# A change to a kernel

A Trainium2 kernel in raw Bass for eight cores. Each change is traced through the code before it is run; then its result is given, and at the end why.

## The inputs

The reference program's inputs, by name, type and shape, before any split over the cores:

~~~text
x: float32 [8, 128, 256]
ctx_2048: float32 [8, 128, 256]
mask_BxS2_bk0: bool [8, 128]
g_xattn: float32 [2]
g_ffn: float32 [2]
L0_ffn_gate_w: float32 [256, 8]
L0_ffn_gate_b: float32 [8]
L0_ffn_w1: float32 [8, 256, 1024]
L0_ffn_b1: float32 [8, 1024]
L0_ffn_w2: float32 [8, 1024, 256]
L0_ffn_b2: float32 [8, 256]
L1_ffn_gate_w: float32 [64, 256]
L1_ffn_experts_w1: float32 [64, 176, 256]
L1_ffn_experts_w2: float32 [64, 256, 176]
L1_ffn_shared_gate_up: float32 [704, 256]
L1_ffn_shared_down: float32 [256, 352]
~~~

## The kernel

This version passes the check below. Parts that the changes do not touch are left out, as marked.

~~~python
import math
import concourse.bass as bass
from concourse import mybir
from contextlib import ExitStack
F32 = mybir.dt.float32
F32R = mybir.dt.float32r
U8 = mybir.dt.uint8
ALU = mybir.AluOpType
ACT = mybir.ActivationFunctionType
AX_X = mybir.AxisListType.X
CORES = 8
P = 128
B, S, D = 8, 128, 256
KD = D // P
E0, F0, TOP0 = 8, 1024, 2
E1, I1, TOP1, SH1 = 64, 176, 6, 352
EPS = 1e-5
NEG = -1e30
LEAST_MAX, LEAST_SUM = -1e29, 1e-30
UNIT = 512
CHUNKS = UNIT // P
PER_EXPERT0 = F0 // UNIT
FIRST1 = E0 * PER_EXPERT0
UNITS = FIRST1 + E1 * I1 // UNIT
UP, DOWN = KD * UNIT, CHUNKS * D
HALVES = slice(0, CHUNKS // 2), slice(CHUNKS // 2, CHUNKS)
REP = P // E1
SH_CHUNKS = -(-SH1 // P)
SH_PAD = SH_CHUNKS * P
SH_UP, SH_DOWN = KD * 2 * SH_PAD, SH_CHUNKS * D
PAIR_SLOTS, SPLIT_SLOTS, HID_SLOTS = 12, 6, 3
X_T, CTX_T, X, MASK = 0, D, 2 * D, 3 * D
GAINS = MASK + S // 4
CTX = GAINS + 4
GATE0 = CTX + D
GATE_B = GATE0 + KD * E0
B1 = GATE_B + E0
GATE1 = B1 + FIRST1 * CHUNKS
PACK = GATE1 + KD * E1
WARM_START, WARM_SCORE0, WARM_SOFTMAX0, WARM_NORM2 = 8, 2, 5, 2
ROUTE_STEP, TURN_STEP, B2_STEP = 1, 4, 6
CATCH_UP, LEAD = 7, 2
def split_by(v):
    if v >= FIRST1:
        return v + LEAD
    return max(1, v) if v <= CATCH_UP else v + 1
def split_in(v):
    return range(split_by(v), min(split_by(v + 1), FIRST1 if v < FIRST1 else UNITS))
def place(v):
    return v if v < FIRST1 else v + 1
SHARED_PLACE = FIRST1
def ups_through(v):
    return v + 1 if v < FIRST1 else v + 3
def flamingo_kernel(nc, pack, b2, w_first, w_pairs, w_last, w_sh_up, w_sh_down, out):
    with ExitStack() as stack:
        def sb(name, shape, dt=F32):
            return stack.enter_context(nc.sbuf_tensor(name, shape, dt))
        def sem(name):
            return stack.enter_context(nc.semaphore(name))
        packed = sb("packed", [P, PACK])
        x_in_t = packed[:, X_T:CTX_T].rearrange("p (k s) -> p k s", k=KD)
        ctx_t = packed[:, CTX_T:X].rearrange("p (k m) -> p k m", k=KD)
        mask_sb = packed[:, MASK:GAINS].bitcast(U8)
        ctx_tg = sb("ctx_tg", [P, KD, S])
        ctx_sb = packed[:, CTX:GATE0]
        gate_sb = [packed[:, GATE0:GATE_B].rearrange("p (k e) -> p k e", k=KD),
                   packed[:, GATE1:PACK].rearrange("p (k e) -> p k e", k=KD)]
        gate_b = packed[:, GATE_B:B1]
        gains = packed[:, GAINS:CTX]
        b2_sb = sb("b2_sb", [E0, D])
        xs = packed[:, X:MASK]
        xn = sb("xn", [P, D])
        xr_t = sb("xr_t", [P, KD, S])
        rstd_on_all = sb("rstd_on_all", [P, S])
# ... lines 75 to 79 left out
        ctx_c = sb("ctx_c", [P, D])
        ctx_low = sb("ctx_low", [P, 1])
        xc_t = sb("xc_t", [P, KD, S])
        xt = sb("xt", [P, KD, S])
        tanh_g = sb("tanh_g", [P, 4])
        ident = sb("ident", [P, P])
        mean_of = sb("mean_of", [P, P])
        minus_half = sb("minus_half", [P, 1])
        stats = sb("stats", [P, 9])
        mean_var = sb("mean_var", [P, 2])
        mean0 = sb("mean0", [P, 1])
        rstd = sb("rstd", [P, 1])
        masked = sb("masked", [P, S])
        zeros = nc.const_aps.tensor(0.0, (P, P), F32)
        probs = sb("probs", [P, S])
        probs_t = sb("probs_t", [P, S])
        score_scale = sb("score_scale", [P, 1])
        minus_scale = sb("minus_scale", [P, 1])
        row_max = sb("row_max", [P, 1])
        neg_max = sb("neg_max", [P, 1])
        row_sum = sb("row_sum", [P, 1])
        row_inv = sb("row_inv", [P, 1])
        row_gain = sb("row_gain", [P, 1])
        row_gate = sb("row_gate", [P, 1])
        minus_mean = sb("minus_mean", [P, 1])
        score1 = sb("score1", [P, KD, D])
        logits = sb("logits", [P, E0])
        shifted = sb("shifted", [P, E0])
# ... lines 108 to 125 left out
        def bank(name):
            return stack.enter_context(nc.psum_tensor(name, [P, 512], F32))
        ps_up = [bank(f"ps_up{i}") for i in range(3)]
        ps_o = [bank(f"ps_o{i}") for i in range(2)]
        ps_a, ps_b, ps_m = bank("ps_a"), bank("ps_b"), bank("ps_m")
        ps_turn = [ps_a, ps_b]
        first_in, second_in, third_in, gate1_in, b2_in, sh_up_in, sh_down_in, stored = (
            sem(n) for n in ("first_in", "second_in", "third_in", "gate1_in", "b2_in", "sh_up_in", "sh_down_in", "stored"))
        first_up_in = sem("first_up_in")
        pair_in = [sem(f"pair_in{s}") for s in range(PAIR_SLOTS)]
        const_ready, vec, gains_ready = (sem(n) for n in ("const_ready", "vec", "gains_ready"))
        mean_done, xc_ready, var_ready, rstd_ready, xt_ready, sums_ready = (
            sem(n) for n in ("mean_done", "xc_ready", "var_ready", "rstd_ready", "xt_ready", "sums_ready"))
        xn_ready = [sem(f"xn_ready{k}") for k in range(KD)]
        x_ready, x_turned, x_kept, mean_spread, rstd_spread = (
            sem(n) for n in ("x_ready", "x_turned", "x_kept", "mean_spread", "rstd_spread"))
        x_low_ready, gate_ready, act_scaled = (
            sem(n) for n in ("x_low_ready", "gate_ready", "act_scaled"))
        ctx_mean_done, ctx_low_ready, ctx_c_ready, read0_mean, normal_ready = (
            sem(n) for n in ("ctx_mean_done", "ctx_low_ready", "ctx_c_ready", "read0_mean", "normal_ready"))
        score0_done, max_ready, scales_ready, probs_ready, probs_turned, probs_t_ready, read0_done = (
            sem(n) for n in ("score0_done", "max_ready", "scales_ready", "probs_ready", "probs_turned", "probs_t_ready", "read0_done"))
        score1_done, score1_ready, read1_done = (sem(n) for n in ("score1_done", "score1_ready", "read1_done"))
        logits_done, shifted_ready, expo_ready = (sem(n) for n in ("logits_done", "shifted_ready", "expo_ready"))
        comb_ready, comb_turned, comb0_t_ready, comb1_t_ready, b2_done = (
# ... lines 151 to 155 left out
        def up_of(v):
            return weights_sb[:, (v - 1) % PAIR_SLOTS, 0:UP].rearrange("p (k f) -> p k f", k=KD)
        def down_of(v):
            return weights_sb[:, v % PAIR_SLOTS, UP:UP + DOWN]
        block = stack.enter_context(nc.Block())
        @block.sync
        def _(sp):
            def load_pair(v):
                if v >= PAIR_SLOTS - 1:
                    sp.wait_ge(up_done, ups_through(v - PAIR_SLOTS + 1))
                if v >= PAIR_SLOTS:
                    sp.wait_ge(w_lo, v - PAIR_SLOTS + 1)
                if v < UNITS - 1:
                    sp.dma_start(weights_sb[:, v % PAIR_SLOTS], w_pairs[v]).then_inc(pair_in[v % PAIR_SLOTS], 16)
                else:
                    sp.dma_start(down_of(v), w_last).then_inc(pair_in[v % PAIR_SLOTS], 16)
            sp.dma_start(packed[:, X_T:CTX_T], pack[:, X_T:CTX_T]).then_inc(first_in, 16)
            sp.dma_start(packed[:, CTX:GATE1], pack[:, CTX:GATE1]).then_inc(third_in, 16)
            sp.dma_start(up_of(0).rearrange("p k f -> p (k f)"), w_first).then_inc(first_up_in, 16)
            for v in range(FIRST1):
                load_pair(v)
            sp.dma_start(packed[:, GATE1:PACK], pack[:, GATE1:PACK]).then_inc(gate1_in, 16)
            sp.dma_start(sh_up_sb[:].rearrange("p k f -> p (k f)"), w_sh_up).then_inc(sh_up_in, 16)
            sp.dma_start(sh_down_sb[:], w_sh_down).then_inc(sh_down_in, 16)
            for v in range(FIRST1, UNITS):
                load_pair(v)
            sp.wait_ge(x_final, 1)
            sp.dma_start(out, xs).then_inc(stored, 16)
            sp.wait_ge(stored, 16)
        @block.gpsimd
        def _(pool):
            def root(n):
                pool.wait_ge(var_ready, n + 1)
                pool.tensor_tensor(rstd[:], mean_var[:, 1:2], minus_half[:], ALU.pow).then_inc(rstd_ready, 1)
            pool.memset(ident[:], 0.0).then_inc(const_ready, 1)
            pool.wait_ge(const_ready, 1)
            pool.affine_select(out=ident[:], in_=ident[:], compare_op=ALU.not_equal, fill=1.0, base=0,
                               pattern=[[-1, P]], channel_multiplier=1).then_inc(const_ready, 1)
            pool.memset(mean_of[:], 1.0 / D).then_inc(const_ready, 1)
            pool.memset(minus_half[:], -0.5).then_inc(const_ready, 1)
            pool.memset(base_e[:], math.e).then_inc(const_ready, 1)
            pool.wait_ge(const_ready, 5)
            root(0)
            pool.wait_ge(rstd_ready, 1)
            pool.tensor_scalar(minus_scale[:], rstd[:], -float(D) ** -0.5, None, ALU.mult).then_inc(scales_ready, 1)
            pool.tensor_scalar(score_scale[:], rstd[:], float(D) ** -0.5, None, ALU.mult).then_inc(scales_ready, 1)
            root(1)
            pool.wait_ge(shifted_ready, 1)
            pool.tensor_tensor(pext[0][:, 0:E0], base_e[:], shifted[:], ALU.pow).then_inc(expo_ready, 1)
            root(2)
            root(3)
        @block.tensor
        def _(pe):
            def keep_warm(times):
                for _ in range(times):
                    nc.tensor.matmul(ps_up[2][:, 0:P], zeros, zeros, start=True, stop=True)
            def spread_deviation(n):
                pe.wait_ge(rstd_ready, n + 1)
                nc.tensor.transpose(ps_b[:, 0:S], rstd[:].broadcast_to([P, P]), ident[:]).then_inc(rstd_spread, 1)
            def first_use(layer, k):
                pe.wait_ge(xt_ready, KD * layer + k + 1)
            def free_bank(task):
                if task - 3 == SHARED_PLACE + 1:
                    pe.wait_ge(scaled, 1)
                elif task >= 3:
                    pe.wait_ge(act_done, task - 2 if task - 3 <= SHARED_PLACE else task - 3)
                return ps_up[task % 3]
            def up(v):
                task = ups_through(v) - 1
                dst = free_bank(task)
                if v == 0:
                    pe.wait_ge(first_up_in, 16)
                else:
                    pe.wait_ge(pair_in[(v - 1) % PAIR_SLOTS], 16 * ((v - 1) // PAIR_SLOTS + 1))
                for c in range(CHUNKS):
                    for k in range(KD):
                        if v == 0 and c == 0:
                            pe.wait_ge(x_kept, k + 1)
                        if v == 1 and c == 0:
                            first_use(0, k)
                        m = nc.tensor.matmul(dst[:, c * S:(c + 1) * S], up_of(v)[:, k, c * P:(c + 1) * P],
                                             (xr_t if v == 0 else xt)[:, k, :], start=k == 0, stop=k == KD - 1)
                    if v == 0 and c == 1:
                        spread_deviation(1)
                m.then_inc(up_done, 1)
            def up_shared_part(part):
                pe.wait_ge(sh_up_in, 16)
                dst = free_bank(SHARED_PLACE + part)
                for c in range(SH_CHUNKS):
                    for k in range(KD):
                        first = part * SH_PAD + c * P
                        m = nc.tensor.matmul(dst[:, c * S:(c + 1) * S], sh_up_sb[:, k, first:first + P],
                                             xc_t[:, k, :], start=k == 0, stop=k == KD - 1)
                m.then_inc(up_done, 1)
            def down_together(at, v, dst, start, stop):
                pe.wait_ge(w_lo, v + 1)
                pe.wait_ge(hid_lo_done, at + 1)
# ... lines 253 to 261 left out
                m.then_inc(down_done, 1)
            def multiply_down(at, chunks, weights, dst, start, stop):
                pe.wait_ge(hid_lo_done, at + 1)
                for c in range(chunks):
                    hi, lo = hid_hi[:, at % HID_SLOTS, c, :], hid_lo[:, at % HID_SLOTS, c, :]
                    cols = slice(c * D, (c + 1) * D)
                    nc.tensor.matmul(dst[:].rearrange("p (h d) -> p h d", h=2), hi, weights[:, :, cols],
                                     start=start and c == 0, stop=False)
                    m = nc.tensor.matmul(dst[:, D:2 * D], lo, weights[:, 0, cols], start=False,
                                         stop=stop and c == chunks - 1)
                m.then_inc(down_done, 1)
            def down0(v):
                expert, part = divmod(v, PER_EXPERT0)
                if part == 0 and expert >= 2:
                    pe.wait_ge(added, expert - 1)
                down_together(v, v, ps_o[expert % 2][:, 0:D], part == 0, part == PER_EXPERT0 - 1)
            def down_shared():
                pe.wait_ge(sh_lo, 1)
                multiply_down(SHARED_PLACE, SH_CHUNKS, sh_split[:], ps_o[0], True, False)
            def down1(v):
                pe.wait_ge(w_lo, v + 1)
                multiply_down(place(v), CHUNKS, split[:, v % SPLIT_SLOTS], ps_o[0], False, v == UNITS - 2)
            def gather_turned(k):
                for h in range(KD):
                    m = nc.tensor.matmul(ps_up[0][:, h * S:(h + 1) * S], score1[:, k, h * P:(h + 1) * P],
                                         ctx_tg[:, k, :], start=False, stop=k == KD - 1 and h == KD - 1)
                return m
            def gate(layer):
                dst = (ps_m[:, 0:E0], ps_o[1][:, D:D + E1])[layer]
                for k in range(KD):
                    m = nc.tensor.matmul(dst, (xt, xc_t)[layer][:, k, :], gate_sb[layer][:, k, :], start=k == 0,
                                         stop=k == KD - 1)
                m.then_inc(logits_done, 1)
            keep_warm(WARM_START)
            pe.wait_ge(const_ready, 3)
            pe.wait_ge(first_in, 16)
            for k in range(KD):
                m = nc.tensor.matmul(ps_a[:, 0:S], mean_of[:], x_in_t[:, k, :], start=k == 0, stop=k == KD - 1)
            m.then_inc(mean_done, 1)
            keep_warm(WARM_SCORE0)
            pe.wait_ge(second_in, 16)
            pe.wait_ge(xc_ready, 1)
            for k in range(KD):
                m = nc.tensor.matmul(ps_o[0][:, 0:S], xc_t[:, k, :], ctx_t[:, k, :], start=k == 0, stop=k == KD - 1)
            m.then_inc(score0_done, 1)
            for k in range(KD):
                m = nc.tensor.matmul(ps_m[:, 0:1], ctx_t[:, k, :], mean_of[:, 0:1], start=k == 0, stop=k == KD - 1)
            m.then_inc(ctx_mean_done, 1)
            keep_warm(WARM_SOFTMAX0)
            pe.wait_ge(probs_ready, 1)
            nc.tensor.transpose(ps_b[:, 0:S], probs[:], ident[:]).then_inc(probs_turned, 1)
            pe.wait_ge(probs_t_ready, 1)
            pe.wait_ge(ctx_c_ready, 1)
            for k in range(KD):
                nc.tensor.matmul((ps_o[1], ps_a)[k][:, 0:P], probs_t[:], ctx_c[:, k * P:(k + 1) * P], start=True,
                                 stop=True).then_inc(read0_done, 1)
            nc.tensor.matmul(ps_m[:, 0:1], probs_t[:], ctx_low[:], start=True, stop=True).then_inc(read0_mean, 1)
            for k in range(KD):
                pe.wait_ge(x_ready, k + 1)
                nc.tensor.transpose(ps_up[k][:, 0:S], xn[:, k * P:(k + 1) * P], ident[:]).then_inc(x_turned, 1)
            up(0)
            up(1)
            gate(0)
            for v in range(2, FIRST1):
                up(v)
                if v == TURN_STEP:
                    pe.wait_ge(comb_ready, 1)
                    nc.tensor.transpose(ps_m[0:E0, 0:S], comb0[:], ident[:]).then_inc(comb_turned, 1)
                if v == B2_STEP:
                    pe.wait_ge(b2_in, 16)
                    pe.wait_ge(comb0_t_ready, 1)
                    nc.tensor.matmul(ps_a[:, 0:D], comb0_t[:], b2_sb[:], start=True, stop=True).then_inc(b2_done, 1)
                down0(v - 2)
            down0(FIRST1 - 2)
            down0(FIRST1 - 1)
            pe.wait_ge(added, E0)
            nc.tensor.matmul(ps_m[:, 0:D], ident[:], xs, start=True, stop=False)
            for h in range(KD):
                nc.tensor.matmul(ps_up[0][:, h * S:(h + 1) * S], xs[:, h * P:(h + 1) * P], ident[:], start=h == 0,
                                 stop=False)
            pe.wait_ge(var_ready, 3)
            nc.tensor.matmul(ps_o[0][:, 0:S], mean_var[:, 0:1].broadcast_to([P, P]), ident[:], start=True, stop=False)
            keep_warm(WARM_NORM2)
            for k in range(KD):
                pe.wait_ge(xn_ready[k], 1)
                nc.tensor.matmul(ps_turn[k][:, 0:D], xn[:, k * P:(k + 1) * P], ctx_sb, start=True, stop=True
                                 ).then_inc(score1_done, 1)
            pe.wait_ge(ctx_tg_ready, 1)
            pe.wait_ge(score1_ready, 1)
            gather_turned(0)
            for k in range(KD):
                pe.wait_ge(sums_ready, k + 1)
                m = nc.tensor.matmul(ps_o[0][:, 0:S], score_sum[:, k:k + 1].broadcast_to([P, P]),
                                     ctx_tg_mean[:, k, :], start=False, stop=k == KD - 1)
            m.then_inc(mean_spread, 1)
            pe.wait_ge(score1_ready, KD)
            gather_turned(1).then_inc(x_turned, 1)
            for k in range(KD):
                m = nc.tensor.matmul(ps_m[:, 0:D], ctx_tg[:, k, :], score1[:, k, :], start=False, stop=k == KD - 1)
            m.then_inc(read1_done, 1)
            pe.wait_ge(xc_ready, 2)
            pe.wait_ge(gate1_in, 16)
            gate(1)
            up_shared_part(0)
# ... lines 366 to 382 left out
        def _(act):
            def upper_weights(v):
                act.wait_ge(pair_in[v % PAIR_SLOTS], 16 * (v // PAIR_SLOTS + 1))
                if v >= SPLIT_SLOTS:
                    act.wait_ge(down_done, place(v - SPLIT_SLOTS) + 1)
                nc.scalar.activation(split[:, v % SPLIT_SLOTS, 0, :], down_of(v), ACT.Copy
                                     ).then_inc(w_hi, 1)
            def upper_shared():
                act.wait_ge(sh_down_in, 16)
                nc.scalar.activation(sh_split[:, 0, :], sh_down_sb[:], ACT.Copy).then_inc(sh_hi, 1)
            def upper_hidden(at, chunks):
                act.wait_ge(scaled, at - SHARED_PLACE + 1)
                act.wait_ge(down_done, at - HID_SLOTS + 1)
                nc.scalar.activation(hid_hi[:, at % HID_SLOTS, 0:chunks, :], hid[:, at % 2, 0:chunks, :], ACT.Copy
                                     ).then_inc(hid_hi_done, 1)
            def gelu(v):
                if v == 0:
                    act.wait_ge(normal_ready, 1)
                act.wait_ge(up_done, ups_through(v))
                if v >= 2:
                    act.wait_ge(hid_lo_done, v - 1)
                for c in range(CHUNKS):
                    col = B1 + v * CHUNKS + c
                    src = act_sb[:, 0, c, :] if v == 0 else ps_up[v % 3][:, c * S:(c + 1) * S]
                    m = nc.scalar.activation(hid[:, v % 2, c, :], src, ACT.Gelu_apprx_tanh, bias=packed[:, col:col + 1])
                m.then_inc(act_done, 1)
            def silu(at, task, chunks):
                act.wait_ge(up_done, task + 1)
                if at >= SHARED_PLACE + 2:
                    act.wait_ge(scaled, at - SHARED_PLACE - 1)
                src = ps_up[task % 3][:, 0:chunks * S]
                if at == SHARED_PLACE:
                    act.wait_ge(gate_ready, 1)
                    src = gate_half[:].rearrange("p c s -> p (c s)")
                nc.scalar.activation(act_sb[:, at % 2, 0:chunks, :].rearrange("p c s -> p (c s)"), src, ACT.Silu
                                     ).then_inc(act_done, 1)
            act.dma_start(packed[:, CTX_T:CTX], pack[:, CTX_T:CTX]).then_inc(second_in, 16)
            act.dma_start(b2_sb[:], b2).then_inc(b2_in, 16)
            nc.scalar.preload_act_table(ACT.Exp)
            act.wait_ge(second_in, 16)
            nc.scalar.activation(tanh_g[:], gains, ACT.Tanh).then_inc(gains_ready, 1)
            act.wait_ge(ctx_mean_done, 1)
            nc.scalar.activation(ctx_low[:], ps_m[:, 0:1], ACT.Copy, scale=-1.0).then_inc(ctx_low_ready, 1)
            act.wait_ge(max_ready, 1)
            act.wait_ge(scales_ready, 2)
            nc.scalar.activation(probs[:], masked[:], ACT.Exp, bias=neg_max[:], scale=score_scale[:]
                                 ).then_inc(probs_ready, 1)
            act.wait_ge(ctx_low_ready, 1)
            act.wait_ge(third_in, 16)
            nc.scalar.activation(ctx_c[:], ctx_sb, ACT.Identity, bias=ctx_low[:]).then_inc(ctx_c_ready, 1)
            act.wait_ge(probs_turned, 1)
            nc.scalar.activation(probs_t[:], ps_b[:, 0:S], ACT.Copy).then_inc(probs_t_ready, 1)
            nc.scalar.preload_act_table(ACT.Gelu_apprx_tanh)
            for k in range(KD):
                act.wait_ge(x_turned, k + 1)
                nc.scalar.activation(xr_t[:, k, :], ps_up[k][:, 0:S], ACT.Copy).then_inc(x_kept, 1)
            upper_weights(0)
            for v in range(FIRST1):
                gelu(v)
                if v == TURN_STEP:
                    act.wait_ge(comb_turned, 1)
                    nc.scalar.activation(comb0_t[:], ps_m[0:E0, 0:S], ACT.Copy).then_inc(comb0_t_ready, 1)
                for u in split_in(v):
                    upper_weights(u)
# ... lines 447 to 449 left out
            act.wait_ge(x_low_ready, 1)
            act.wait_ge(rstd_ready, 3)
            nc.scalar.activation(xn[:, P:D], x_low[:, P:D], ACT.Copy, scale=rstd[:]).then_inc(xn_ready[1], 1)
            for k in range(KD):
                act.wait_ge(score1_done, k + 1)
# ... lines 455 to 457 left out
            for u in range(FIRST1 + 1, FIRST1 + LEAD):
                upper_weights(u)
            act.wait_ge(var_ready, 4)
            nc.scalar.activation(xs, ps_m[:, 0:D], ACT.Copy).then_inc(x_saved, 1)
            act.wait_ge(shifted_ready, 2)
            nc.scalar.activation(pext[1][:, 0:E1], ps_o[1][:, D:D + E1], ACT.Exp, bias=neg_max[:], scale=rstd[:]
# ... lines 464 to 484 left out
        def _(dve):
            count = [0]
            def link(ins):
                count[0] += 1
                ins.then_inc(vec, 1)
                dve.wait_ge(vec, count[0])
            def count_in(ins):
                count[0] += 1
                ins.then_inc(vec, 1)
            def statistics(x):
                link(nc.vector.bn_stats(stats[:, 0:6], x))
                nc.vector.bn_aggr(mean_var[:], stats[:]).then_inc(var_ready, 1)
            def lower_weights(v):
                dve.wait_ge(w_hi, v + 1)
                slot = v % SPLIT_SLOTS
                nc.vector.tensor_tensor(split[:, slot, 1, :], down_of(v),
                                        split[:, slot, 0, :].bitcast(F32), ALU.subtract).then_inc(w_lo, 1)
            def lower_shared():
                dve.wait_ge(sh_hi, 1)
                nc.vector.tensor_tensor(sh_split[:, 1, :], sh_down_sb[:], sh_split[:, 0, :].bitcast(F32),
                                        ALU.subtract).then_inc(sh_lo, 1)
            def lower_hidden(at, chunks):
                slot = at % HID_SLOTS
                nc.vector.tensor_tensor(hid_lo[:, slot, 0:chunks, :], hid[:, at % 2, 0:chunks, :],
                                        hid_hi[:, slot, 0:chunks, :].bitcast(F32), ALU.subtract
                                        ).then_inc(hid_lo_done, 1)
            def split_hidden0(v):
                dve.wait_ge(act_done, v + 1)
                if v >= HID_SLOTS:
                    dve.wait_ge(down_done, v - HID_SLOTS + 1)
                link(nc.vector.tensor_copy(hid_hi[:, v % HID_SLOTS], hid[:, v % 2]))
                lower_hidden(v, CHUNKS)
            def shift0():
                dve.wait_ge(logits_done, 1)
                link(nc.vector.tensor_tensor(logits[:], ps_m[:, 0:E0], gate_b, ALU.add))
                link(nc.vector.tensor_reduce(row_max[:], logits[:], AX_X, ALU.max))
                nc.vector.tensor_scalar(shifted[:], logits[:], row_max[:], None, ALU.subtract
                                        ).then_inc(shifted_ready, 1)
            def shift1():
                dve.wait_ge(logits_done, 2)
                link(nc.vector.tensor_reduce(row_max[:], ps_o[1][:, D:D + E1], AX_X, ALU.max))
                dve.wait_ge(rstd_ready, 4)
                nc.vector.tensor_scalar(neg_max[:], row_max[:], -1.0, rstd[:], ALU.mult, ALU.mult
                                        ).then_inc(shifted_ready, 1)
            def choose(layer):
                n, top = ((E0, TOP0), (E1, TOP1))[layer]
                dve.wait_ge(expo_ready, layer + 1)
                link(nc.vector.max(top8[:], pext[layer][:]))
                count_in(nc.vector.tensor_reduce(row_sum[:], top8[:, 0:top], AX_X, ALU.add))
                link(nc.vector.memset(top8[:, top:8], -1.0))
                count_in(nc.vector.match_replace(prep[layer][:], top8[:], pext[layer][:], 0.0))
                link(nc.vector.reciprocal(row_inv[:], row_sum[:]))
                if layer == 0:
                    count_in(nc.vector.tensor_tensor(row_inv[:], row_inv[:], tanh_g[:, 2:3], ALU.mult))
                link(nc.vector.tensor_tensor(chosen[:, 0:n], pext[layer][:, 0:n], prep[layer][:, 0:n], ALU.subtract))
            def route0():
                choose(0)
                nc.vector.tensor_scalar(comb0[:], chosen[:, 0:E0], row_inv[:], None, ALU.mult
                                        ).then_inc(comb_ready, 1)
            def route1():
                choose(1)
                nc.vector.tensor_scalar(comb1[:], chosen[:].unsqueeze(2).broadcast_to([P, E1, REP]), row_inv[:], None,
                                        ALU.mult).then_inc(comb_ready, 1)
            def add_expert(e):
                dve.wait_ge(down_done, PER_EXPERT0 * (e + 1))
                nc.vector.scalar_tensor_tensor(xs, ps_o[e % 2][:, 0:D], comb0[:, e:e + 1], xs, ALU.mult, ALU.add
                                               ).then_inc(added, 1)
                dve.wait_ge(added, e + 1)
            def scale(v):
                at = place(v)
                dve.wait_ge(act_done, at + 1)
                if at >= SHARED_PLACE + 2:
                    dve.wait_ge(hid_hi_done, at - SHARED_PLACE - 1)
                dve.wait_ge(hid_lo_done, at - 1)
                nc.vector.tensor_tensor(hid[:, at % 2], act_sb[:, at % 2],
                                        comb1_t[:].unsqueeze(1).broadcast_to([P, CHUNKS, S]), ALU.mult
                                        ).then_inc(scaled, 1)
            def lower_hidden1(at, chunks):
                dve.wait_ge(hid_hi_done, at - SHARED_PLACE + 1)
                lower_hidden(at, chunks)
            nc.vector.memset(masked[:], NEG)
            nc.vector.memset(pext[0][:], -1.0)
            nc.vector.memset(stats[:, 6:8], 0.0)
            nc.vector.memset(stats[:, 8:9], D * EPS)
            link(nc.vector.memset(pext[1][:], -1.0))
            dve.wait_ge(first_in, 16)
            dve.wait_ge(mean_done, 1)
            nc.vector.tensor_tensor(xc_t[:], x_in_t, ps_a[:, 0:S].unsqueeze(1).broadcast_to([P, KD, S]), ALU.subtract
                                    ).then_inc(xc_ready, 1)
            dve.wait_ge(second_in, 16)
            statistics(xs)
            dve.wait_ge(score0_done, 1)
            link(nc.vector.copy_predicated(masked[:], mask_sb, ps_o[0][:, 0:S]))
            link(nc.vector.tensor_reduce(row_max[:], masked[:], AX_X, ALU.max))
            dve.wait_ge(scales_ready, 1)
            nc.vector.tensor_scalar(neg_max[:], row_max[:], LEAST_MAX, minus_scale[:], ALU.max, ALU.mult
                                    ).then_inc(max_ready, 1)
            dve.wait_ge(gains_ready, 1)
            count_in(nc.vector.tensor_scalar(row_gate[:], row_max[:], NEG, tanh_g[:, 0:1], ALU.is_gt, ALU.mult))
            count_in(nc.vector.tensor_scalar(xn[:], xs, mean_var[:, 0:1], None, ALU.subtract))
            count_in(nc.vector.tensor_copy(mean0[:], mean_var[:, 0:1]))
            dve.wait_ge(probs_ready, 1)
            link(nc.vector.tensor_reduce(row_sum[:], probs[:], AX_X, ALU.add))
            link(nc.vector.tensor_scalar(row_sum[:], row_sum[:], LEAST_SUM, None, ALU.max))
            link(nc.vector.reciprocal(row_inv[:], row_sum[:]))
            link(nc.vector.tensor_tensor(row_gain[:], row_inv[:], row_gate[:], ALU.mult))
            for k in range(KD):
                half = slice(k * P, (k + 1) * P)
                dve.wait_ge(read0_done, k + 1)
                nc.vector.scalar_tensor_tensor(xn[:, half], (ps_o[1], ps_a)[k][:, 0:P], row_gain[:], xn[:, half],
                                               ALU.mult, ALU.add).then_inc(x_ready, 1)
            dve.wait_ge(x_ready, KD)
            statistics(xn[:])
            dve.wait_ge(read0_mean, 1)
            link(nc.vector.scalar_tensor_tensor(minus_mean[:], ps_m[:, 0:1], row_gain[:], mean0[:], ALU.mult,
                                                ALU.subtract))
            count_in(nc.vector.tensor_scalar(xs, xn[:], minus_mean[:], None, ALU.subtract))
            dve.wait_ge(x_kept, KD)
            dve.wait_ge(rstd_spread, 1)
            for k in range(KD):
                nc.vector.tensor_tensor(xt[:, k, :], xr_t[:, k, :], ps_b[:, 0:S], ALU.mult).then_inc(xt_ready, 1)
            link(nc.vector.tensor_copy(rstd_on_all[:], ps_b[:, 0:S]))
            dve.wait_ge(up_done, 1)
            nc.vector.tensor_tensor(act_sb[:, 0], ps_up[0][:].rearrange("p (c s) -> p c s", c=CHUNKS),
                                    rstd_on_all[:].unsqueeze(1).broadcast_to([P, CHUNKS, S]), ALU.mult
                                    ).then_inc(normal_ready, 1)
            lower_weights(0)
            shift0()
# ... lines 613 to 629 left out
            statistics(xs)
            dve.wait_ge(var_ready, 3)
            nc.vector.tensor_scalar(x_low[:], xs, mean_var[:, 0:1], None, ALU.subtract).then_inc(x_low_ready, 1)
            dve.wait_ge(x_low_ready, 1)
            dve.wait_ge(rstd_ready, 3)
            nc.vector.tensor_scalar(xn[:, 0:P], x_low[:, 0:P], rstd[:], None, ALU.mult).then_inc(xn_ready[0], 1)
            lower_weights(FIRST1)
            for k in range(KD):
                dve.wait_ge(score1_ready, k + 1)
                nc.vector.tensor_reduce(score_sum[:, k:k + 1], score1[:, k, :], AX_X, ALU.add).then_inc(sums_ready, 1)
            dve.wait_ge(mean_spread, 1)
            link(nc.vector.tensor_copy(mean_on_all[:], ps_o[0][:, 0:S]))
# ... lines 642 to 697 left out
def kernel(**inputs):
# ... lines 699 to 702 left out
    def up_units(cols, width):
        return cols.reshape(KD, P, -1, width).transpose(2, 1, 0, 3).reshape(-1, P, KD * width)
    def down_units(rows, n):
        return rows.reshape(-1, n, P, D).transpose(0, 2, 1, 3).reshape(-1, P, n * D)
    def by_chunk(rows):
        return rows.reshape(E1, I1 // REP, REP, D).transpose(1, 0, 2, 3).reshape(E1 * I1, D)
# ... lines 709 to 716 left out
    w_sh_down = down_units(np.concatenate([a["L1_ffn_shared_down"].T, gap]), SH_CHUNKS)[0]
    def by_feature(cols):
        return cols.reshape(KD, P, -1).transpose(1, 0, 2).reshape(P, -1)
    def on_all(row):
        return np.repeat(row[None], P, axis=0)
    gains = np.concatenate([a["g_xattn"], a["g_ffn"]])
# ... lines 723 to 725 left out
    for core in range(CORES):
        x, ctx = a["x"][core], a["ctx_2048"][core]
        mask = on_all(a["mask_BxS2_bk0"][core].astype(np.uint8)).view(np.float32)
        own = {
            "pack": np.concatenate([by_feature(x.T), by_feature(ctx.T), x, mask, on_all(gains), ctx,
                                    by_feature(a["L0_ffn_gate_w"]), on_all(a["L0_ffn_gate_b"]),
                                    a["L0_ffn_b1"].reshape(-1, P).T, by_feature(a["L1_ffn_gate_w"].T)], axis=1),
        }
        maps.append({f"in_{k}": np.ascontiguousarray(v) for k, v in {**own, **shared}.items()})
    nc = bacc.Bacc("TRN2", target_bir_lowering=False, num_devices=1)
    args = {n: nc.dram_tensor(n, v.shape, mybir.dt.from_np(v.dtype), kind="ExternalInput").ap()
            for n, v in maps[0].items()}
    out = nc.dram_tensor("out_x", (S, D), F32, kind="ExternalOutput").ap()
# ... lines 739 to 743 left out
~~~

## The check

Each version is built for the chip and then run in the instruction-level simulator with its race detector on. The run must end, and the outputs must be finite and agree with the reference within bounds. A version can fail by a data race, a semaphore race, a deadlock, NaN or inf, wrong values, a read of memory that it has not written, or a refusal by the build. The simulator fills memory that was never written with NaN and refuses most reads of bytes that still belong to an earlier tile.

## Change 1, to the kernel above

~~~diff
--- before.py
+++ after.py
@@ -29,15 +29,14 @@
 SH_PAD = SH_CHUNKS * P
 SH_UP, SH_DOWN = KD * 2 * SH_PAD, SH_CHUNKS * D
 PAIR_SLOTS, SPLIT_SLOTS, HID_SLOTS = 12, 6, 3
-X_T, CTX_T, X, MASK = 0, D, 2 * D, 3 * D
+X_T, CTX_T, MASK = 0, D, 2 * D
 GAINS = MASK + S // 4
-CTX = GAINS + 4
-GATE0 = CTX + D
+GATE0 = GAINS + 4
 GATE_B = GATE0 + KD * E0
 B1 = GATE_B + E0
 GATE1 = B1 + FIRST1 * CHUNKS
 PACK = GATE1 + KD * E1
-WARM_START, WARM_SCORE0, WARM_SOFTMAX0, WARM_NORM2 = 8, 2, 5, 2
+WARM_START, WARM_SOFTMAX0, WARM_NORM2 = 8, 2, 2
 ROUTE_STEP, TURN_STEP, B2_STEP = 1, 4, 6
 CATCH_UP, LEAD = 7, 2
 def split_by(v):
@@ -59,16 +58,17 @@
             return stack.enter_context(nc.semaphore(name))
         packed = sb("packed", [P, PACK])
         x_in_t = packed[:, X_T:CTX_T].rearrange("p (k s) -> p k s", k=KD)
-        ctx_t = packed[:, CTX_T:X].rearrange("p (k m) -> p k m", k=KD)
+        ctx_t = packed[:, CTX_T:MASK].rearrange("p (k m) -> p k m", k=KD)
         mask_sb = packed[:, MASK:GAINS].bitcast(U8)
         ctx_tg = sb("ctx_tg", [P, KD, S])
-        ctx_sb = packed[:, CTX:GATE0]
+        ctx_rows = sb("ctx_rows", [P, D])
         gate_sb = [packed[:, GATE0:GATE_B].rearrange("p (k e) -> p k e", k=KD),
                    packed[:, GATE1:PACK].rearrange("p (k e) -> p k e", k=KD)]
         gate_b = packed[:, GATE_B:B1]
-        gains = packed[:, GAINS:CTX]
+        gains = packed[:, GAINS:GATE0]
         b2_sb = sb("b2_sb", [E0, D])
-        xs = packed[:, X:MASK]
+        x_rows = sb("x_rows", [P, D])
+        xs = x_rows[:]
         xn = sb("xn", [P, D])
         xr_t = sb("xr_t", [P, KD, S])
         rstd_on_all = sb("rstd_on_all", [P, S])
@@ -87,21 +87,19 @@
         minus_half = sb("minus_half", [P, 1])
         stats = sb("stats", [P, 9])
         mean_var = sb("mean_var", [P, 2])
-        mean0 = sb("mean0", [P, 1])
         rstd = sb("rstd", [P, 1])
-        masked = sb("masked", [P, S])
+        masked = sb("masked", [P, S + 1])
         zeros = nc.const_aps.tensor(0.0, (P, P), F32)
-        probs = sb("probs", [P, S])
+        probs = sb("probs", [P, S + 1])
         probs_t = sb("probs_t", [P, S])
+        probs_g = sb("probs_g", [P, S])
         score_scale = sb("score_scale", [P, 1])
-        minus_scale = sb("minus_scale", [P, 1])
         row_max = sb("row_max", [P, 1])
         neg_max = sb("neg_max", [P, 1])
         row_sum = sb("row_sum", [P, 1])
         row_inv = sb("row_inv", [P, 1])
         row_gain = sb("row_gain", [P, 1])
         row_gate = sb("row_gate", [P, 1])
-        minus_mean = sb("minus_mean", [P, 1])
         score1 = sb("score1", [P, KD, D])
         logits = sb("logits", [P, E0])
         shifted = sb("shifted", [P, E0])
@@ -129,22 +127,24 @@
         ps_o = [bank(f"ps_o{i}") for i in range(2)]
         ps_a, ps_b, ps_m = bank("ps_a"), bank("ps_b"), bank("ps_m")
         ps_turn = [ps_a, ps_b]
-        first_in, second_in, third_in, gate1_in, b2_in, sh_up_in, sh_down_in, stored = (
-            sem(n) for n in ("first_in", "second_in", "third_in", "gate1_in", "b2_in", "sh_up_in", "sh_down_in", "stored"))
+        first_in, second_in, gate1_in, b2_in, sh_up_in, sh_down_in, stored = (
+            sem(n) for n in ("first_in", "second_in", "gate1_in", "b2_in", "sh_up_in", "sh_down_in", "stored"))
         first_up_in = sem("first_up_in")
         pair_in = [sem(f"pair_in{s}") for s in range(PAIR_SLOTS)]
         const_ready, vec, gains_ready = (sem(n) for n in ("const_ready", "vec", "gains_ready"))
         mean_done, xc_ready, var_ready, rstd_ready, xt_ready, sums_ready = (
             sem(n) for n in ("mean_done", "xc_ready", "var_ready", "rstd_ready", "xt_ready", "sums_ready"))
         xn_ready = [sem(f"xn_ready{k}") for k in range(KD)]
-        x_ready, x_turned, x_kept, mean_spread, rstd_spread = (
-            sem(n) for n in ("x_ready", "x_turned", "x_kept", "mean_spread", "rstd_spread"))
+        rows_turned, ctx_turned, ctx_rows_ready, gain_ready, gain_spread, probs_g_ready = (
+            sem(n) for n in ("rows_turned", "ctx_turned", "ctx_rows_ready", "gain_ready", "gain_spread", "probs_g_ready"))
+        x_turned, x_kept, mean_spread, rstd_spread = (
+            sem(n) for n in ("x_turned", "x_kept", "mean_spread", "rstd_spread"))
         x_low_ready, gate_ready, act_scaled = (
             sem(n) for n in ("x_low_ready", "gate_ready", "act_scaled"))
-        ctx_mean_done, ctx_low_ready, ctx_c_ready, read0_mean, normal_ready = (
-            sem(n) for n in ("ctx_mean_done", "ctx_low_ready", "ctx_c_ready", "read0_mean", "normal_ready"))
-        score0_done, max_ready, scales_ready, probs_ready, probs_turned, probs_t_ready, read0_done = (
-            sem(n) for n in ("score0_done", "max_ready", "scales_ready", "probs_ready", "probs_turned", "probs_t_ready", "read0_done"))
+        ctx_mean_done, ctx_low_ready, ctx_c_ready, normal_ready = (
+            sem(n) for n in ("ctx_mean_done", "ctx_low_ready", "ctx_c_ready", "normal_ready"))
+        score0_done, max_ready, scale_ready, probs_ready, probs_turned, probs_t_ready, read0_done = (
+            sem(n) for n in ("score0_done", "max_ready", "scale_ready", "probs_ready", "probs_turned", "probs_t_ready", "read0_done"))
         score1_done, score1_ready, read1_done = (sem(n) for n in ("score1_done", "score1_ready", "read1_done"))
         logits_done, shifted_ready, expo_ready = (sem(n) for n in ("logits_done", "shifted_ready", "expo_ready"))
         comb_ready, comb_turned, comb0_t_ready, comb1_t_ready, b2_done = (
@@ -170,7 +170,6 @@
                 else:
                     sp.dma_start(down_of(v), w_last).then_inc(pair_in[v % PAIR_SLOTS], 16)
             sp.dma_start(packed[:, X_T:CTX_T], pack[:, X_T:CTX_T]).then_inc(first_in, 16)
-            sp.dma_start(packed[:, CTX:GATE1], pack[:, CTX:GATE1]).then_inc(third_in, 16)
             sp.dma_start(up_of(0).rearrange("p k f -> p (k f)"), w_first).then_inc(first_up_in, 16)
             for v in range(FIRST1):
                 load_pair(v)
@@ -197,8 +196,7 @@
             pool.wait_ge(const_ready, 5)
             root(0)
             pool.wait_ge(rstd_ready, 1)
-            pool.tensor_scalar(minus_scale[:], rstd[:], -float(D) ** -0.5, None, ALU.mult).then_inc(scales_ready, 1)
-            pool.tensor_scalar(score_scale[:], rstd[:], float(D) ** -0.5, None, ALU.mult).then_inc(scales_ready, 1)
+            pool.tensor_scalar(score_scale[:], rstd[:], float(D) ** -0.5, None, ALU.mult).then_inc(scale_ready, 1)
             root(1)
             pool.wait_ge(shifted_ready, 1)
             pool.tensor_tensor(pext[0][:, 0:E0], base_e[:], shifted[:], ALU.pow).then_inc(expo_ready, 1)
@@ -235,9 +233,14 @@
                             first_use(0, k)
                         m = nc.tensor.matmul(dst[:, c * S:(c + 1) * S], up_of(v)[:, k, c * P:(c + 1) * P],
                                              (xr_t if v == 0 else xt)[:, k, :], start=k == 0, stop=k == KD - 1)
-                    if v == 0 and c == 1:
-                        spread_deviation(1)
+                    if v == 0 and c == 0:
+                        pe.wait_ge(ctx_rows_ready, 1)
+                        nc.tensor.matmul(ps_o[1][:, 0:D], probs_g[:], ctx_rows[:], start=False, stop=True
+                                         ).then_inc(read0_done, 1)
                 m.then_inc(up_done, 1)
+                if v == 0:
+                    gate(0)
+                    spread_deviation(1)
             def up_shared_part(part):
                 pe.wait_ge(sh_up_in, 16)
                 dst = free_bank(SHARED_PLACE + part)
@@ -289,7 +292,7 @@
             def gate(layer):
                 dst = (ps_m[:, 0:E0], ps_o[1][:, D:D + E1])[layer]
                 for k in range(KD):
-                    m = nc.tensor.matmul(dst, (xt, xc_t)[layer][:, k, :], gate_sb[layer][:, k, :], start=k == 0,
+                    m = nc.tensor.matmul(dst, (xr_t, xc_t)[layer][:, k, :], gate_sb[layer][:, k, :], start=k == 0,
                                          stop=k == KD - 1)
                 m.then_inc(logits_done, 1)
             keep_warm(WARM_START)
@@ -298,7 +301,10 @@
             for k in range(KD):
                 m = nc.tensor.matmul(ps_a[:, 0:S], mean_of[:], x_in_t[:, k, :], start=k == 0, stop=k == KD - 1)
             m.then_inc(mean_done, 1)
-            keep_warm(WARM_SCORE0)
+            for k in range(KD):
+                m = nc.tensor.matmul(ps_o[1][:, k * P:(k + 1) * P], x_in_t[:, k, :], ident[:], start=k == 0,
+                                     stop=k == KD - 1)
+            m.then_inc(rows_turned, 1)
             pe.wait_ge(second_in, 16)
             pe.wait_ge(xc_ready, 1)
             for k in range(KD):
@@ -307,21 +313,25 @@
             for k in range(KD):
                 m = nc.tensor.matmul(ps_m[:, 0:1], ctx_t[:, k, :], mean_of[:, 0:1], start=k == 0, stop=k == KD - 1)
             m.then_inc(ctx_mean_done, 1)
+            for k in range(KD):
+                m = nc.tensor.matmul(ps_a[:, k * P:(k + 1) * P], ctx_t[:, k, :], ident[:], start=k == 0,
+                                     stop=k == KD - 1)
+            m.then_inc(ctx_turned, 1)
+            for k in range(KD):
+                nc.tensor.matmul(ps_up[k][:, 0:S], ident[:], xc_t[:, k, :], start=True, stop=False)
             keep_warm(WARM_SOFTMAX0)
             pe.wait_ge(probs_ready, 1)
-            nc.tensor.transpose(ps_b[:, 0:S], probs[:], ident[:]).then_inc(probs_turned, 1)
-            pe.wait_ge(probs_t_ready, 1)
+            nc.tensor.transpose(ps_b[:, 0:S], probs[:, 0:S], ident[:]).then_inc(probs_turned, 1)
+            pe.wait_ge(gain_ready, 1)
+            pe.wait_ge(ctx_low_ready, 1)
+            nc.tensor.transpose(ps_m[:, 0:S], row_gain[:].broadcast_to([P, P]), ident[:]).then_inc(gain_spread, 1)
+            pe.wait_ge(probs_g_ready, 1)
             pe.wait_ge(ctx_c_ready, 1)
             for k in range(KD):
-                nc.tensor.matmul((ps_o[1], ps_a)[k][:, 0:P], probs_t[:], ctx_c[:, k * P:(k + 1) * P], start=True,
-                                 stop=True).then_inc(read0_done, 1)
-            nc.tensor.matmul(ps_m[:, 0:1], probs_t[:], ctx_low[:], start=True, stop=True).then_inc(read0_mean, 1)
-            for k in range(KD):
-                pe.wait_ge(x_ready, k + 1)
-                nc.tensor.transpose(ps_up[k][:, 0:S], xn[:, k * P:(k + 1) * P], ident[:]).then_inc(x_turned, 1)
+                nc.tensor.matmul(ps_up[k][:, 0:S], ctx_c[:, k * P:(k + 1) * P], probs_g[:], start=False, stop=True
+                                 ).then_inc(x_turned, 1)
             up(0)
             up(1)
-            gate(0)
             for v in range(2, FIRST1):
                 up(v)
                 if v == TURN_STEP:
@@ -344,7 +354,7 @@
             keep_warm(WARM_NORM2)
             for k in range(KD):
                 pe.wait_ge(xn_ready[k], 1)
-                nc.tensor.matmul(ps_turn[k][:, 0:D], xn[:, k * P:(k + 1) * P], ctx_sb, start=True, stop=True
+                nc.tensor.matmul(ps_turn[k][:, 0:D], xn[:, k * P:(k + 1) * P], ctx_rows[:], start=True, stop=True
                                  ).then_inc(score1_done, 1)
             pe.wait_ge(ctx_tg_ready, 1)
             pe.wait_ge(score1_ready, 1)
@@ -416,26 +426,26 @@
                     src = gate_half[:].rearrange("p c s -> p (c s)")
                 nc.scalar.activation(act_sb[:, at % 2, 0:chunks, :].rearrange("p c s -> p (c s)"), src, ACT.Silu
                                      ).then_inc(act_done, 1)
-            act.dma_start(packed[:, CTX_T:CTX], pack[:, CTX_T:CTX]).then_inc(second_in, 16)
+            act.dma_start(packed[:, CTX_T:GATE1], pack[:, CTX_T:GATE1]).then_inc(second_in, 16)
             act.dma_start(b2_sb[:], b2).then_inc(b2_in, 16)
             nc.scalar.preload_act_table(ACT.Exp)
             act.wait_ge(second_in, 16)
             nc.scalar.activation(tanh_g[:], gains, ACT.Tanh).then_inc(gains_ready, 1)
             act.wait_ge(ctx_mean_done, 1)
             nc.scalar.activation(ctx_low[:], ps_m[:, 0:1], ACT.Copy, scale=-1.0).then_inc(ctx_low_ready, 1)
+            act.wait_ge(ctx_low_ready, 1)
+            act.wait_ge(ctx_turned, 1)
+            nc.scalar.activation(ctx_c[:], ps_a[:, 0:D], ACT.Identity, bias=ctx_low[:]).then_inc(ctx_c_ready, 1)
             act.wait_ge(max_ready, 1)
-            act.wait_ge(scales_ready, 2)
-            nc.scalar.activation(probs[:], masked[:], ACT.Exp, bias=neg_max[:], scale=score_scale[:]
+            act.wait_ge(scale_ready, 1)
+            nc.scalar.activation(probs[:, 0:S], masked[:, 0:S], ACT.Exp, bias=neg_max[:], scale=score_scale[:]
                                  ).then_inc(probs_ready, 1)
-            act.wait_ge(ctx_low_ready, 1)
-            act.wait_ge(third_in, 16)
-            nc.scalar.activation(ctx_c[:], ctx_sb, ACT.Identity, bias=ctx_low[:]).then_inc(ctx_c_ready, 1)
             act.wait_ge(probs_turned, 1)
             nc.scalar.activation(probs_t[:], ps_b[:, 0:S], ACT.Copy).then_inc(probs_t_ready, 1)
-            nc.scalar.preload_act_table(ACT.Gelu_apprx_tanh)
             for k in range(KD):
                 act.wait_ge(x_turned, k + 1)
                 nc.scalar.activation(xr_t[:, k, :], ps_up[k][:, 0:S], ACT.Copy).then_inc(x_kept, 1)
+            nc.scalar.preload_act_table(ACT.Gelu_apprx_tanh)
             upper_weights(0)
             for v in range(FIRST1):
                 gelu(v)
@@ -516,7 +526,8 @@
                 lower_hidden(v, CHUNKS)
             def shift0():
                 dve.wait_ge(logits_done, 1)
-                link(nc.vector.tensor_tensor(logits[:], ps_m[:, 0:E0], gate_b, ALU.add))
+                dve.wait_ge(rstd_ready, 2)
+                link(nc.vector.scalar_tensor_tensor(logits[:], ps_m[:, 0:E0], rstd[:], gate_b, ALU.mult, ALU.add))
                 link(nc.vector.tensor_reduce(row_max[:], logits[:], AX_X, ALU.max))
                 nc.vector.tensor_scalar(shifted[:], logits[:], row_max[:], None, ALU.subtract
                                         ).then_inc(shifted_ready, 1)
@@ -562,7 +573,9 @@
             def lower_hidden1(at, chunks):
                 dve.wait_ge(hid_hi_done, at - SHARED_PLACE + 1)
                 lower_hidden(at, chunks)
-            nc.vector.memset(masked[:], NEG)
+            nc.vector.memset(masked[:, 0:S], NEG)
+            nc.vector.memset(masked[:, S:S + 1], LEAST_MAX)
+            nc.vector.memset(probs[:, S:S + 1], LEAST_SUM)
             nc.vector.memset(pext[0][:], -1.0)
             nc.vector.memset(stats[:, 6:8], 0.0)
             nc.vector.memset(stats[:, 8:9], D * EPS)
@@ -571,34 +584,29 @@
             dve.wait_ge(mean_done, 1)
             nc.vector.tensor_tensor(xc_t[:], x_in_t, ps_a[:, 0:S].unsqueeze(1).broadcast_to([P, KD, S]), ALU.subtract
                                     ).then_inc(xc_ready, 1)
+            dve.wait_ge(rows_turned, 1)
+            statistics(ps_o[1][:, 0:D])
             dve.wait_ge(second_in, 16)
-            statistics(xs)
             dve.wait_ge(score0_done, 1)
-            link(nc.vector.copy_predicated(masked[:], mask_sb, ps_o[0][:, 0:S]))
+            link(nc.vector.copy_predicated(masked[:, 0:S], mask_sb, ps_o[0][:, 0:S]))
             link(nc.vector.tensor_reduce(row_max[:], masked[:], AX_X, ALU.max))
-            dve.wait_ge(scales_ready, 1)
-            nc.vector.tensor_scalar(neg_max[:], row_max[:], LEAST_MAX, minus_scale[:], ALU.max, ALU.mult
-                                    ).then_inc(max_ready, 1)
+            dve.wait_ge(rstd_ready, 1)
+            nc.vector.scalar_tensor_tensor(neg_max[:], row_max[:], -float(D) ** -0.5, rstd[:], ALU.mult, ALU.mult
+                                           ).then_inc(max_ready, 1)
             dve.wait_ge(gains_ready, 1)
-            count_in(nc.vector.tensor_scalar(row_gate[:], row_max[:], NEG, tanh_g[:, 0:1], ALU.is_gt, ALU.mult))
-            count_in(nc.vector.tensor_scalar(xn[:], xs, mean_var[:, 0:1], None, ALU.subtract))
-            count_in(nc.vector.tensor_copy(mean0[:], mean_var[:, 0:1]))
+            count_in(nc.vector.tensor_scalar(row_gate[:], row_max[:], LEAST_MAX, tanh_g[:, 0:1], ALU.is_gt, ALU.mult))
+            dve.wait_ge(ctx_turned, 1)
+            nc.vector.tensor_copy(ctx_rows[:], ps_a[:, 0:D]).then_inc(ctx_rows_ready, 1)
             dve.wait_ge(probs_ready, 1)
             link(nc.vector.tensor_reduce(row_sum[:], probs[:], AX_X, ALU.add))
-            link(nc.vector.tensor_scalar(row_sum[:], row_sum[:], LEAST_SUM, None, ALU.max))
             link(nc.vector.reciprocal(row_inv[:], row_sum[:]))
-            link(nc.vector.tensor_tensor(row_gain[:], row_inv[:], row_gate[:], ALU.mult))
-            for k in range(KD):
-                half = slice(k * P, (k + 1) * P)
-                dve.wait_ge(read0_done, k + 1)
-                nc.vector.scalar_tensor_tensor(xn[:, half], (ps_o[1], ps_a)[k][:, 0:P], row_gain[:], xn[:, half],
-                                               ALU.mult, ALU.add).then_inc(x_ready, 1)
-            dve.wait_ge(x_ready, KD)
-            statistics(xn[:])
-            dve.wait_ge(read0_mean, 1)
-            link(nc.vector.scalar_tensor_tensor(minus_mean[:], ps_m[:, 0:1], row_gain[:], mean0[:], ALU.mult,
-                                                ALU.subtract))
-            count_in(nc.vector.tensor_scalar(xs, xn[:], minus_mean[:], None, ALU.subtract))
+            nc.vector.tensor_tensor(row_gain[:], row_inv[:], row_gate[:], ALU.mult).then_inc(gain_ready, 1)
+            dve.wait_ge(probs_t_ready, 1)
+            dve.wait_ge(gain_spread, 1)
+            nc.vector.tensor_tensor(probs_g[:], probs_t[:], ps_m[:, 0:S], ALU.mult).then_inc(probs_g_ready, 1)
+            dve.wait_ge(read0_done, 1)
+            statistics(ps_o[1][:, 0:D])
+            count_in(nc.vector.tensor_copy(xs, ps_o[1][:, 0:D]))
             dve.wait_ge(x_kept, KD)
             dve.wait_ge(rstd_spread, 1)
             for k in range(KD):
@@ -727,7 +735,7 @@
         x, ctx = a["x"][core], a["ctx_2048"][core]
         mask = on_all(a["mask_BxS2_bk0"][core].astype(np.uint8)).view(np.float32)
         own = {
-            "pack": np.concatenate([by_feature(x.T), by_feature(ctx.T), x, mask, on_all(gains), ctx,
+            "pack": np.concatenate([by_feature(x.T), by_feature(ctx.T), mask, on_all(gains),
                                     by_feature(a["L0_ffn_gate_w"]), on_all(a["L0_ffn_gate_b"]),
                                     a["L0_ffn_b1"].reshape(-1, P).T, by_feature(a["L1_ffn_gate_w"].T)], axis=1),
         }
~~~

### Trace

1. Hunks in order.
- Constants: `X` and `CTX` leave the pack. MASK=512, GAINS=544, GATE0=548, GATE_B=564, B1=572, GATE1=636, PACK=764.
- SBUF: `ctx_rows`, `x_rows` (now `xs`) and `probs_g` are new. `masked` and `probs` are one column wider. `mean0`, `minus_scale` and `minus_mean` go.
- Semaphores: `third_in`, `x_ready` and `read0_mean` go, and `scales_ready` becomes `scale_ready`. `rows_turned`, `ctx_turned`, `ctx_rows_ready`, `gain_ready`, `gain_spread` and `probs_g_ready` arrive.
- SP and Pool: one DMA and one scale instruction go.
- PE: x rows go to `ps_o[1]`, ctx rows to `ps_a`, the xc_t seed to `ps_up[0..1]` and the gain spread to `ps_m`. The read is added to `ps_o[1]` inside `up(0)`. `gate(0)` and the deviation spread follow `up(0)`.
- ACT: wider second DMA, `ctx_c` from `ps_a`, Gelu preload later.
- DVE: `shift0` scales by rstd, guard columns are set, statistics read `ps_o[1]`, `ctx_rows` is copied from `ps_a`, `probs_g` is formed and `xs` is copied from `ps_o[1]`.
- Host: the concatenation changes.

2. Does the pack agree? The host gives 256 (x.T), 256 (ctx.T), 32 (mask), 4 (gains), 16 (gate_w), 8 (gate_b), 64 (b1) and 128, a sum of 764. `packed[:, CTX_T:GATE1]` brings columns 256 to 635 under `second_in`. PE, ACT and DVE each wait `second_in` 16 before their first use of ctx_t, gains, mask, gate_b or b1. The ranges agree. `kernel` is partly left out.

3. x rows: `matmul(ps_o[1][:, k*P:(k+1)*P], x_in_t[:, k, :], ident[:], start=k == 0, ...)`. For k=0, start clears the whole bank's bits and fills columns 0-127. For k=1, the bits of columns 128-255 are clear, so it overwrites. The Trainium skill (PSUM) states that rule. `const_ready` 3 covers ident, and `first_in` covers x.

4. Does the bank hold x until the read is added? `keep_warm` writes `ps_up[2]`, and the other PE writes before `up(0)` go to ps_o[0], ps_m, ps_a, ps_up and ps_b. The read has `start=False` with bits 0-255 set, so on the chip it adds. On the chip the earlier `stop=True` clears nothing. The result is x + probs_g.T @ ctx_rows, which equals the old xs. The first `statistics` read of this bank precedes `probs_g_ready` in DVE order, and PE waits on that.

5. The centred, turned form: `ps_up[k]` gets ident.T @ xc_t with start=True, then ctx_c[:, chunk].T @ probs_g with start=False. Shapes are [feature, s] on both sides. `ps_m` holds gain[s] on every partition, so probs_g[m,s]=probs_t[m,s]*gain[s]. `keep_warm` stays in bank 2, so no seed is cleared. ACT copies at `x_turned` 1 and 2. Values match the old transpose of xn.

6. Guard columns: `masked[:, S]`=-1e29 replaces the max with LEAST_MAX, and `probs[:, S]`=1e-30 bounds the sum. For a wholly masked row, row_max=-1e29 and exp of a huge negative number gives 0, the sum is 1e-30 and the inverse is a finite 1e30. Probabilities are 0, so the product is 0. The memsets precede a linked memset on the same queue. No NaN arises.

7. rstd: `neg_max` reads it after `rstd_ready` 1. Could `root(1)` overwrite it early? It needs `var_ready` 2, from the second statistics, which come after `probs_ready`. That needs `max_ready` and `scale_ready`, so both readers are finished. `shift0` waits `rstd_ready` 2 and `root(2)` needs the third statistics, later on DVE. mean_var is rewritten only after DVE has waited `rstd_ready` 1.

8. Operands: `scalar_tensor_tensor(logits, ps_m, rstd, gate_b)` has one PSUM tensor. `probs_t` times `ps_m` likewise. PSUM reads of fp32 are legal for bn_stats and tensor_copy. All SBUF tensors start at partition 0.

9. Deadlock around `up(0)`: PE needs `x_kept` 1 and 2 from ACT, which needs only `x_turned`. After c=0, PE waits `ctx_rows_ready` 1, given before DVE waits `probs_ready`. It then gives `read0_done` 1, and DVE's wait is now 1. `up_done` becomes 1, `gate(0)` gives `logits_done` 1 and `spread_deviation(1)` waits `rstd_ready` 2, which follows the second statistics. `up(1)` waits `xt_ready`. Every wait has an earlier source. `x_turned` ends at 2 here and 3 after the gather, as before.

10. ps_m reuse: ctx mean, read by ACT; then the gain transpose after `ctx_low_ready`; then the DVE read; then `gate(0)`, behind `probs_g_ready`. ps_b: `probs_g_ready` follows `probs_t_ready`, so ACT has finished with it before the deviation spread. Both are ordered.

11. ps_o[1] after the read: DVE runs statistics and the copy to xs. The next PE writer is `down0(2)`; down_together waits `hid_lo_done` 3, produced later on DVE. The first `add_expert` is in left-out lines; links such as the one on `rstd_on_all` stand behind the xs copy.

12. ps_a: PE waits `xc_ready` 1 before the ctx turn, so DVE's mean read is over. Two readers follow. ACT: `wait_ge(ctx_low_ready, 1)`, `wait_ge(ctx_turned, 1)`, `activation(ctx_c[:], ps_a[:, 0:D], ...)`. DVE: `wait_ge(gains_ready, 1)`, `wait_ge(ctx_turned, 1)`, `tensor_copy(ctx_rows[:], ps_a[:, 0:D])`. Does anything hold one behind the other?

13. DVE never waits `ctx_c_ready` (only PE does). `gains_ready` comes from the earlier Tanh, and `rstd_ready` 1 from Pool. In the other direction, ACT issues ctx_c before `wait_ge(max_ready, 1)`, and even `max_ready` precedes the DVE copy. The next link, `probs_ready`, stands behind the DVE copy. So the two full-width reads of one bank, all four quadrants, are unordered and start from the same semaphore. DVE first does copy_predicated, reduce, neg_max and row_gate after `score0_done`, while PE does four more matmuls before `ctx_turned`, so the reads can come close in time.

14. Is that a conflict? The Trainium skill (PSUM) says that any two engines on one bank and quadrant at the same time collide, ScalarE read with VectorE read included, and that colliding reads mostly return wrong data. Before the change ctx_c came from SBUF. Elsewhere the kernel has `act.wait_ge(var_ready, 4)` before ACT reads `ps_m`, consistent with keeping a DVE reader off that bank, though the matching DVE lines are left out.

15. Remaining places: B2_STEP writes ps_a after `ctx_c_ready` and `ctx_rows_ready` were both waited on. The Gelu preload moves behind plain copies. xn is first written in norm 2, before its readers.

16. Weighing: arithmetic and counts close. The one open pair is the ACT and DVE reads of `ps_a`, a bank conflict by the chip's rule. No byte is written there, so a detector that looks only at writes, or at overlap in its own timing, would let it through. The forecast is a bank conflict reported as a race, with a pass nearly as likely.

Verdict before the run: it fails with a data race (chance of passing: 47 in 100).

### Result

The version failed with a data race.

~~~text
PsumBankConflict: PSUM bank conflict (core 0): Activation READ(ps_a) and the earlier DVE READ(ps_a) both use PSUM bank 5, partitions 0-31, and nothing orders them: the earlier instruction is DVE instruction #15 and engine Activation is only synchronized with DVE instructions through #8.
Prior Instruction I-1527 : DVE TensorCopy wait:S[ctx_turned]>=1 out=[dt.float32@ctx_rows_set:[[256, 128], [1, 256]]] in=[dt.float32@ps_a_set:[[512, 128], [1, 256]]]  update:S[ctx_rows_ready]++1
Current Instruction I-1127 : ACT Activation wait:S[ctx_turned]>=1 out=[dt.float32@ctx_c_set:[[256, 128], [1, 256]]] in=[dt.float32@ps_a_set:[[512, 128], [1, 256]], dt.float32@ctx_low_set:[[1, 128], [1, 1]], 1, 0] func=ActivationFunctionType.Identity  update:S[ctx_c_ready]++1
~~~

## Why change 1 failed

Another version passed the same check. Against the failing version:

~~~diff
--- before.py
+++ after.py
@@ -36,7 +36,7 @@
 B1 = GATE_B + E0
 GATE1 = B1 + FIRST1 * CHUNKS
 PACK = GATE1 + KD * E1
-WARM_START, WARM_SOFTMAX0, WARM_NORM2 = 8, 2, 2
+WARM_START, WARM_SOFTMAX0, WARM_NORM2 = 8, 1, 2
 ROUTE_STEP, TURN_STEP, B2_STEP = 1, 4, 6
 CATCH_UP, LEAD = 7, 2
 def split_by(v):
@@ -319,6 +319,9 @@
             m.then_inc(ctx_turned, 1)
             for k in range(KD):
                 nc.tensor.matmul(ps_up[k][:, 0:S], ident[:], xc_t[:, k, :], start=True, stop=False)
+            pe.wait_ge(var_ready, 1)
+            for k in range(KD):
+                nc.tensor.matmul(ps_o[1][:, k * P:(k + 1) * P], x_in_t[:, k, :], ident[:], start=k == 0, stop=False)
             keep_warm(WARM_SOFTMAX0)
             pe.wait_ge(probs_ready, 1)
             nc.tensor.transpose(ps_b[:, 0:S], probs[:, 0:S], ident[:]).then_inc(probs_turned, 1)
@@ -595,7 +598,7 @@
                                            ).then_inc(max_ready, 1)
             dve.wait_ge(gains_ready, 1)
             count_in(nc.vector.tensor_scalar(row_gate[:], row_max[:], LEAST_MAX, tanh_g[:, 0:1], ALU.is_gt, ALU.mult))
-            dve.wait_ge(ctx_turned, 1)
+            dve.wait_ge(ctx_c_ready, 1)
             nc.vector.tensor_copy(ctx_rows[:], ps_a[:, 0:D]).then_inc(ctx_rows_ready, 1)
             dve.wait_ge(probs_ready, 1)
             link(nc.vector.tensor_reduce(row_sum[:], probs[:], AX_X, ALU.add))
~~~

After `ctx_turned` reaches 1, ACT runs `activation(ctx_c[:], ps_a[:, 0:D], ...)` and DVE runs `tensor_copy(ctx_rows[:], ps_a[:, 0:D])`. Both read bank 5 on all 128 partitions. The message names the first quadrant.

ACT's waits on `ctx_low_ready` and `ctx_turned` carry DVE progress only through PE's `xc_ready` wait. The seven memsets and the `xc_t` subtraction are the #8 in the message. Then come two statistics instructions, copy_predicated, reduce, `neg_max` and `row_gate`, so the copy is #15. DVE's wait on `gains_ready` covers only ACT's earlier Tanh, so neither read is held behind the other.

The deciding rule is in the message and in the PSUM skill page: two engines on one bank and quadrant must be ordered, reads included. Before the change ACT read `ctx_sb` in SBUF, so ACT had no read of `ps_a` there.

The repair's `dve.wait_ge(ctx_c_ready, 1)` starts the copy after ACT's read completes, which is a real cure. On a chip, overlapping reads would raise `PSUM_COLLISION` and mostly return wrong data. The message lists DVE's read as the earlier one, but the code fixes no order between the two. Whether they overlap on a chip depends on timing, and this version was not run on one.

The trace in hindsight. Steps 12 and 13 decided it: they name both `ps_a` readers and find no wait in either direction. Step 14 adds the rule that read against read counts.

One false entry, harmless here: step 1's "wider second DMA". The old slice `CTX_T:CTX` ran from 256 to 804, 548 columns. The new `CTX_T:GATE1` runs from 256 to 636, 380 columns, so it is narrower.

The result settles step 16's doubt about a detector "that looks only at writes": two reads were reported. It does not settle step 4's add onto the bank after `stop=True`, because the run failed on the bank conflict and the passing version seeds `ps_o[1]` again with `stop=False`. Steps 2, 11 and 14 touched left-out lines and said so. The trace named no second fault.

To carry over. When a change moves an operand from SBUF to a PSUM bank, list every engine that reads that bank. Check that a semaphore orders each pair of engines, since a shared wait on the producer does not order two readers.
